# A change to a kernel

A Trainium2 kernel in raw Bass. Each change is traced through the code before it is run; then its result is given, and at the end why.

## The inputs

The reference program's inputs, by name, type and shape:

~~~text
x: float32 [128, 128, 128]
adj: float32 [128, 128, 128]
L0_gnn_Wq: float32 [128, 128]
L0_gnn_bq: float32 [128]
L0_gnn_Wk: float32 [128, 128]
L0_gnn_bk: float32 [128]
L0_gnn_Wv: float32 [128, 128]
L0_gnn_bv: float32 [128]
L0_gnn_Wo: float32 [128, 128]
L0_gnn_bo: float32 [128]
L0_ffn_Wr: float32 [128, 8]
L0_ffn_W1s: float32 [128, 512]
L0_ffn_b1s: float32 [512]
L0_ffn_W2s: float32 [512, 128]
L0_ffn_b2s: float32 [128]
L0_ffn_W1p: float32 [8, 128, 512]
L0_ffn_b1p: float32 [8, 512]
L0_ffn_W2p: float32 [8, 512, 128]
L0_ffn_b2p: float32 [8, 128]
~~~

## The kernel

This version passes the check below. Parts that the changes do not touch are left out, as marked.

~~~python
from contextlib import ExitStack
import concourse.bass as bass
from concourse import mybir
ALU = mybir.AluOpType
ACT = mybir.ActivationFunctionType
AX_X = mybir.AxisListType.X
F32 = mybir.dt.float32
U32 = mybir.dt.uint32
I32 = mybir.dt.int32
F16 = mybir.dt.float16
BF16 = mybir.dt.bfloat16
P = 128
NT = 128
GT = 4
NG = NT // GT
H = 8
HD = 16
VW = 2 * HD
HH = H // 2
NEG = -9000000000000000.0
EPS = 1e-5
E = 8
EA = E + 1
FC = 4
F = FC * P
TOP = 2
SHARED = E
UT = GT * P
WHOLE = TOP * NT * P // UT - E
HALF = UT // 2
NU = WHOLE + (TOP * NT * P - WHOLE * UT) // HALF + E
ROW = P + 2
REGION = NT * P + UT
assert REGION % P == 0 and (E - 1) * REGION // P + NT <= 2048
BLANK = E * REGION
SENT = NG - 5
KEPT = SENT + 2
SCALE_COLS = (NT + 1) * E
XS = 64.0
WS = 64.0
HS = 16.0
def attention_phase(nc, ctx, d, x_res, x_rows, row_words, logits, rt, row_sent, xT_dram, slots_dram):
    def sb(name, shape, dt=F32):
        return ctx.enter_context(nc.sbuf_tensor(name, shape, dt))
    def ps(name, shape, dt=F32):
        return ctx.enter_context(nc.psum_tensor(name, shape, dt))
    def sem(name):
        return ctx.enter_context(nc.semaphore(name))
# ... lines 49 to 52 left out
    wq, wk, wv, wo = (sb(n, [P, P]) for n in ("wq", "wk", "wv", "wo"))
    wr = sb("wr", [P, E])
    wr64 = sb("wr64", [P, E])
    wr16 = sb("wr16", [P, 2, E], F16)
    cols = sb("cols", [P, 3])
    parity = sb("parity", [P, 2])
    eq = sb("eq", [P, GT, E])
    key = sb("key", [P, GT])
    pick = rt.pick
    count = pick[:, :, GT]
    qb = sb("qb", [P, 1])
    kb = sb("kb", [P, 2])
    bv_mat = sb("bv_mat", [P, P])
    bo_rows = sb("bo_rows", [P, P])
    out_bias = sb("out_bias", [P, P])
    adj = sb("adj", [P, 2, GT, P])
    negmask = sb("negmask", [P, 2, GT, P], BF16)
    xn = sb("xn", [P, GT, P])
    xnT = sb("xnT", [P, GT * P])
    QT = sb("QT", [P, 2, GT * P])
    KT = sb("KT", [P, 2, 2, GT * P])
    V = sb("V", [P, 2, GT, H, VW])
    probs = sb("probs", [P, 2, H, P])
    pT = sb("pT", [P, 2, H, P])
    oT = sb("oT", [P, 2, P])
    attn = sb("attn", [P, 2, GT, H, HD])
    attnT = sb("attnT", [P, GT * P])
    xc2 = sb("xc2", [P, GT, P])
    x16 = sb("x16", [P, GT, 2, P], F16)
    xT = sb("xT", [P, 2, 2, GT * P], F16)
    bn1 = sb("bn1", [P, GT, 6])
    mv1 = sb("mv1", [P, 2, GT, 2])
    rs1 = sb("rs1", [P, 2, GT])
    bn2 = sb("bn2", [P, GT, 6])
    mv2 = sb("mv2", [P, GT, 2])
    ve1 = sb("ve1", [P, GT])
    ve2 = sb("ve2", [P, GT])
    half = sb("half", [P, GT])
    rs2s = sb("rs2s", [P, GT])
    smax = sb("smax", [P, H])
    turn = sb("turn_dve", [P, 1])
    rden = sb("rden", [P, H])
    S = ps("S", [P, 4, 512])
    PT = ps("PT", [P, HH, P])
    OD = ps("OD", [P, 512])
    ON = ps("ON", [P, 512])
    M0 = ps("M0", [P, 512])
    M16 = M0[:, :].bitcast(F16).rearrange("p (a t) -> p a t", a=2)
    S_heads = S[:, :, 0:2 * P].rearrange("p r (e k) -> p r e k", e=2)
    RANK = ON[:, H * VW:H * VW + GT * E].rearrange("p (j e) -> p j e", e=E)
    ON_heads = ON[:, 0:H * VW].rearrange("p (h c) -> p h c", h=H)
    consts = sem("consts")
    prep = sem("prep")
    bias_ps = sem("bias_ps")
    x_loaded = [sem("x_loaded0"), sem("x_loaded1")]
    adj_loaded = [sem("adj_loaded0"), sem("adj_loaded1")]
    names = ["bn1_done", "aggr1", "xn_ready", "mask_ready", "bias_added", "xT_ps", "xT_sb", "q_ps", "q_sb",
             "k_ps", "k_sb", "v_ps", "v_sb", "aT_ps", "aT_sb", "out_ps", "x2_done", "bn2_done", "aggr2", "rs1_done", "rs2_done", "ve1_done", "ve2_done", "rows_kept", "xc1_done", "xc2_done",
             "xs2_done", "hi_done", "split_done", "x2T_ps", "x2T_sb", "lg_ps", "lg_sb",
             "top_done", "eq_done", "keyed", "key_done", "pick_done", "rest_done", "rank_ps", "counted", "slot_terms", "slot_ready",
             "s_ps", "max_done", "sub_done", "exp_done", "pt_ps", "pt_sb", "pv_ps", "o_sb", "on_ps", "rec_done", "norm_done"]
    s = {n: sem(n) for n in names}
    def wait(eng, name, count):
        if not (isinstance(count, int) and count <= 0):
            eng.wait_ge(s[name], count)
    def set_up(eng, g):
        if not isinstance(g, int):
            eng.wait_ge(prep, 4)
    def has(g, off=0, n=NG):
        return not isinstance(g, int) or 0 <= g - off < n
    M0_ORDER = [("aT", 2, "aT_sb"), ("lg", 4, "lg_sb"), ("out", 2, "x2_done"), ("xT", -1, "xT_sb"),
                ("Q", -1, "q_sb"), ("K", -1, "k_sb"), ("V", -1, "v_sb"), ("x2T", 3, "x2T_sb")]
    def m0_free(pe, task, g):
        at = [t[0] for t in M0_ORDER].index(task)
        while True:
            at -= 1
            if at < 0:
                at, g = len(M0_ORDER) - 1, g - 1
                if isinstance(g, int) and g < -1:
                    return
            _, off, emptied = M0_ORDER[at]
            if has(g, off):
                wait(pe, emptied, g - off + 1)
                return
    ids_set = sem("ids_set")
    scan_steps = sem("scan_steps")
    xT_stored = [sem("xT_stored0"), sem("xT_stored1")]
    NCONST = 13
    distance = probs[:, :, :, :].rearrange("p b h k -> p (b h k)").bitcast(I32)[:, 0:SCALE_COLS]
    phase = pT[:, :, :, :].rearrange("p b h k -> p (b h k)").bitcast(I32)[:, 0:SCALE_COLS]
    nc_block = ctx.enter_context(nc.Block())
    @nc_block.sync
    def _(sp):
        for dst, src in ((ident[:], d["ident"]), (parity[:], d["parity"]), (wq[:], d["Wq"]), (wk[:], d["Wk"]),
                         (wv[:], d["Wv"]), (wo[:], d["Wo"]), (wr[:], d["Wr"]),
                         (cols[:, 0:1], d["bq"].unsqueeze(1)), (cols[:, 1:2], d["bk"].unsqueeze(1)),
                         (cols[:, 2:3], d["bv"].unsqueeze(1)),
                         (bo_rows[:], d["bo"].unsqueeze(0).to_broadcast([P, P])),
                         (rt.keys[:], d["rank_key"].unsqueeze(0).to_broadcast([P, E])),
                         (xc2[:, 0], d["before"])):
            sp.dma_start(dst, src).then_inc(consts, 16)
        def load_x(g, q):
            if not isinstance(g, int) or g >= 2:
                sp.wait_ge(x_loaded[q], g // 2 * 16 if isinstance(g, int) else (g - q) * 8)
            sp.dma_start(x_res[:, bass.ds(g * GT, GT), :],
                         d["x"][bass.ds(g * GT, GT)].rearrange("b t c -> t b c")).then_inc(x_loaded[q], 16)
        def load_adj(g, q):
            wait(sp, "mask_ready", g - 1)
            sp.dma_start(adj[:, q], d["adj"][bass.ds(g * GT, GT)].rearrange("b t c -> t b c")).then_inc(adj_loaded[q], 16)
        def store_xT(g, q):
            wait(sp, "x2T_sb", g + 1)
            sp.dma_start(xT_dram[bass.ds(g, 1)].rearrange("o p a t -> p o a t"),
                         xT[:, q].unsqueeze(1)).then_inc(xT_stored[q], 16)
        def keep_rows(g):
            wait(sp, "split_done", g + 1)
            sp.dma_start(x_rows[:, bass.ds(g * GT, GT), 0:2 * P], x16[:].rearrange("p j a c -> p j (a c)"))\
                .then_inc(s["rows_kept"], 16)
        load_x(0, 0)
        load_adj(0, 0)
# ... lines 172 to 194 left out
        for g in range(NG - 6, NG):
            store_xT(g, g % 2)
            if g + 1 < NG:
                keep_rows(g + 1)
        sp.wait_ge(s["rows_kept"], 16 * NG)
        sp.wait_ge(xT_stored[0], 16 * NG // 2)
        sp.wait_ge(xT_stored[1], 16 * NG // 2)
# ... lines 202 to 216 left out
    def _(pool):
# ... lines 218 to 224 left out
        def norm1(g, q):
            wait(pool, "aggr1", g + 1)
            wait(pool, "xT_ps", g)
            pool.tensor_scalar(ve1[:], mv1[:, q, :, 1], EPS, None, ALU.add).then_inc(s["ve1_done"], 1)
            wait(pool, "ve1_done", g + 1)
            pool.tensor_tensor(rs1[:, q], ve1[:], half[:], ALU.pow).then_inc(s["rs1_done"], 1)
            xg = x_res[:, bass.ds(g * GT, GT), :]
            pool.wait_ge(s["rs1_done"], 1)
            pool.tensor_tensor(xn[:], xg, mv1[:, q, :, 0:1].to_broadcast([P, GT, P]),
                               ALU.subtract).then_inc(s["xc1_done"], 1)
            wait(pool, "rs1_done", g + 1)
            wait(pool, "xc1_done", g + 1)
            pool.tensor_tensor(xn[:], xn[:], rs1[:, q].unsqueeze(2).to_broadcast([P, GT, P]),
                               ALU.mult).then_inc(s["xn_ready"], 1)
            set_up(pool, g)
            wait(pool, "xn_ready", g + 1)
# ... lines 241 to 244 left out
        def split(g):
            wait(pool, "aggr2", g + 1)
            wait(pool, "split_done", g)
            pool.tensor_scalar(ve2[:], mv2[:, :, 1], EPS, 1.0 / (XS * XS), ALU.add, ALU.mult).then_inc(s["ve2_done"], 1)
            wait(pool, "ve2_done", g + 1)
            pool.tensor_tensor(rs2s[:], ve2[:], half[:], ALU.pow).then_inc(s["rs2_done"], 1)
            pool.tensor_tensor(xc2[:], x_res[:, bass.ds(g * GT, GT), :], mv2[:, :, 0:1].to_broadcast([P, GT, P]),
                               ALU.subtract).then_inc(s["xc2_done"], 1)
            wait(pool, "rs2_done", g + 1)
            wait(pool, "xc2_done", g + 1)
            pool.tensor_tensor(xc2[:], xc2[:], rs2s[:].unsqueeze(2).to_broadcast([P, GT, P]),
                               ALU.mult).then_inc(s["xs2_done"], 1)
            set_up(pool, g)
            wait(pool, "x2T_ps", g)
            wait(pool, "rows_kept", 16 * g)
            wait(pool, "xs2_done", g + 1)
            pool.tensor_copy(x16[:, :, 0], xc2[:]).then_inc(s["hi_done"], 1)
            wait(pool, "hi_done", g + 1)
            pool.tensor_tensor(x16[:, :, 1], xc2[:], x16[:, :, 0], ALU.subtract).then_inc(s["split_done"], 1)
        def mask(g, q):
            pool.wait_ge(adj_loaded[q], (g // 2 + 1) * 16)
            wait(pool, "s_ps", (g - 1) * GT)
            pool.tensor_scalar(negmask[:, q], adj[:, q], 0.0, NEG, ALU.is_le, ALU.mult).then_inc(s["mask_ready"], 1)
        def scatter(g, j, paced=None):
            if paced is not None and paced < NT:
                wait(pool, "s_ps", paced + 1)
            wait(pool, "slot_ready", g + 1)
            wait(pool, "rows_kept", 16 * (g + 1))
            if g:
                pool.wait_ge(row_sent[j], 16 * g)
            pool.indirect_dma_start(slots_dram, bass.IndirectOffsetOnAxis(ap=rt.pair_slot[:, g * GT + j, 0:1], axis=0),
                                    row_words[:, g * GT + j, :], None).then_inc(row_sent[j], 16)
# ... lines 277 to 281 left out
        for g in range(NG + 3):
            late = has(g, 5) and g < NG
            if late:
                scatter(g - 5, 0, g * GT)
            if has(g, -1):
                mask(g + 1, (g + 1) % 2)
            if late:
                scatter(g - 5, 1, g * GT + 1)
            if has(g, -2):
                norm1(g + 2, g % 2)
            if late:
                scatter(g - 5, 2)
            if has(g, 2):
                split(g - 2)
            if late:
                scatter(g - 5, 3)
    @nc_block.vector
    def _(dve):
        dve.wait_ge(consts, 16 * NCONST)
        dve.wait_ge(prep, 4)
        dve.tensor_scalar(wr64[:], wr[:], WS, None, ALU.mult).then_inc(prep, 1)
        dve.tensor_scalar(bv_mat[:], ones[:], cols[:, 2:3], None, ALU.mult).then_inc(prep, 1)
        dve.tensor_scalar(qb[:], cols[:, 0:1], 0.25, None, ALU.mult).then_inc(prep, 1)
        dve.tensor_scalar(kb[:], parity[:], cols[:, 1:2], None, ALU.mult).then_inc(prep, 1)
        dve.wait_ge(prep, 8)
        dve.tensor_copy(wr16[:, 0], wr64[:]).then_inc(prep, 1)
        dve.wait_ge(prep, 9)
        dve.tensor_tensor(wr16[:, 1], wr64[:], wr16[:, 0], ALU.subtract).then_inc(prep, 1)
        dve.wait_ge(ids_set, 1)
        dve.tensor_scalar(phase, distance, E - 1, None, ALU.bitwise_and).then_inc(scan_steps, 1)
        dve.wait_ge(scan_steps, 1)
        dve.tensor_scalar(rt.later[:], phase, 0.0, None, ALU.is_equal).then_inc(scan_steps, 1)
        dve.wait_ge(scan_steps, 2)
        dve.scalar_tensor_tensor(out=rt.later[:], in0=distance, scalar=float(E), in1=rt.later[:],
                                 op0=ALU.is_ge, op1=ALU.mult).then_inc(scan_steps, 1)
        dve.tensor_copy(rt.before[:], xc2[:, 0]).then_inc(scan_steps, 1)
        dve.memset(rt.ones[:], 1.0).then_inc(scan_steps, 1)
        dve.tensor_scalar(rt.base[:], rt.keys[:], -float(REGION), float(E * REGION), ALU.mult, ALU.add).then_inc(scan_steps, 1)
        dve.wait_ge(scan_steps, 6)
        dve.tensor_scalar(count[:, 0], rt.base[:], 1.0 / P, None, ALU.mult).then_inc(s["counted"], 1)
        dve.wait_ge(bias_ps, 1)
        dve.tensor_tensor(out_bias[:], M0[:, 0:P], bo_rows[:], ALU.add).then_inc(prep, 1)
        def stats1(g, q):
            set_up(dve, g)
            dve.wait_ge(x_loaded[q], (g // 2 + 1) * 16 if isinstance(g, int) else (g - q) * 8 + 16)
            wait(dve, "xn_ready", g - 1)
            wait(dve, "aggr1", g)
            for j in range(GT):
                last = dve.bn_stats(bn1[:, j, :], x_res[:, g * GT + j, :])
            last.then_inc(s["bn1_done"], 1)
        def gather1(g, q):
            wait(dve, "bn1_done", g + 1)
            if not isinstance(g, int):
                dve.memset(turn[:], 0.0)
            for j in range(GT):
                last = dve.bn_aggr(mv1[:, q, j, :], bn1[:, j, :])
            last.then_inc(s["aggr1"], 1)
        def residual(g):
            wait(dve, "out_ps", g + 1)
            wait(dve, "bias_added", g + 1)
            xg = x_res[:, bass.ds(g * GT, GT), :]
            dve.tensor_tensor(xg, M0[:, :].rearrange("p (j c) -> p j c", j=GT), xg, ALU.add).then_inc(s["x2_done"], 1)
        def stats2(g):
            set_up(dve, g)
            wait(dve, "x2_done", g + 1)
            wait(dve, "aggr2", g)
            for j in range(GT):
                last = dve.bn_stats(bn2[:, j, :], x_res[:, g * GT + j, :])
            last.then_inc(s["bn2_done"], 1)
        def gather2(g):
            set_up(dve, g)
            wait(dve, "bn2_done", g + 1)
            wait(dve, "xs2_done", g)
            for j in range(GT):
                last = dve.bn_aggr(mv2[:, j, :], bn2[:, j, :])
            last.then_inc(s["aggr2"], 1)
        def normalise(t, g, q, j):
            wait(dve, "on_ps", t + 1)
            wait(dve, "norm_done", t)
            dve.reciprocal(rden[:], ON_heads[:, :, HD]).then_inc(s["rec_done"], 1)
            wait(dve, "rec_done", t + 1)
            if j == 0:
                wait(dve, "aT_ps", g - 1)
            dve.tensor_tensor(attn[:, q, j], ON_heads[:, :, 0:HD], rden[:].unsqueeze(2).to_broadcast([P, H, HD]),
                              ALU.mult).then_inc(s["norm_done"], 1)
        def softmax_shift(t, b):
            wait(dve, "s_ps", t + 1)
            wait(dve, "sub_done", t)
            dve.tensor_reduce(smax[:].rearrange("p (r e) -> p r e", e=2), S_heads, AX_X, ALU.max).then_inc(s["max_done"], 1)
            wait(dve, "max_done", t + 1)
            wait(dve, "pt_ps", 2 * (t - 1))
            dve.tensor_tensor(probs[:, b].rearrange("p (r e) k -> p r e k", e=2), S_heads,
                              smax[:].rearrange("p (r e) -> p r e", e=2).unsqueeze(3).to_broadcast([P, 4, 2, P]),
                              ALU.subtract).then_inc(s["sub_done"], 1)
        def choose(g, q):
            set_up(dve, g)
            lg = logits[:, bass.ds(g * GT, GT), :]
            top = rt.top1[:, bass.ds(g * GT, GT)]
            keys = rt.keys[:].unsqueeze(1).to_broadcast([P, GT, E])
            wait(dve, "lg_sb", g + 1)
            dve.tensor_reduce(top, lg, AX_X, ALU.max).then_inc(s["top_done"], 1)
            set_up(dve, g)
            wait(dve, "top_done", g + 1)
            dve.tensor_tensor(eq[:], lg, top.unsqueeze(2).to_broadcast([P, GT, E]), ALU.is_equal).then_inc(s["eq_done"], 1)
            wait(dve, "eq_done", g + 1)
            dve.tensor_tensor(eq[:], eq[:], keys, ALU.mult).then_inc(s["keyed"], 1)
            wait(dve, "keyed", g + 1)
            dve.tensor_reduce(key[:], eq[:], AX_X, ALU.max).then_inc(s["key_done"], 1)
            wait(dve, "key_done", g + 1)
            dve.tensor_tensor(pick[:, q, 0:GT], key[:].unsqueeze(2).to_broadcast([P, GT, E]), keys,
                              ALU.is_equal).then_inc(s["pick_done"], 1)
            set_up(dve, g)
            wait(dve, "pick_done", g + 1)
            dve.scalar_tensor_tensor(out=lg, in0=pick[:, q, 0:GT], scalar=-3.0e38, in1=lg,
                                     op0=ALU.mult, op1=ALU.add).then_inc(s["rest_done"], 1)
        def place(g, q, turned):
            wait(dve, "rank_ps", g + 1)
            wait(dve, "on_ps", turned)
            dve.tensor_tensor(eq[:], RANK, pick[:, q, 0:GT], ALU.mult).then_inc(s["slot_terms"], 1)
            with nc.allow_low_precision(reason="whole numbers up to 2048"):
                dve.tensor_reduce(count[:, 1 - q], pick[:, q].rearrange("p j e -> p e j"), AX_X, ALU.add).then_inc(s["counted"], 1)
            set_up(dve, g)
            wait(dve, "slot_terms", g + 1)
            with nc.allow_low_precision(reason="whole numbers below 2 ** 24"):
                dve.tensor_reduce(rt.pair_slot[:, bass.ds(g * GT, GT), 0], eq[:], AX_X, ALU.add).then_inc(s["slot_ready"], 1)
        def step(g, q):
            if isinstance(g, int) and g == -1:
                stats1(0, 0)
                gather1(0, 0)
                stats1(1, 1)
                gather1(1, 1)
                return
            for j in range(GT):
                t = g * GT + j
                if j == 0 and has(g, -2):
                    stats1(g + 2, q)
                if j == 2 and has(g, 2):
                    stats2(g - 2)
                if has(t, 0, NT):
                    softmax_shift(t, j % 2)
                if j == 1 and has(g, 2):
                    residual(g - 2)
                if j == 3 and has(g, 4):
                    place(g - 4, q, min(t - 2, NT) if isinstance(t, int) else t - 2)
                if has(t, 3, NT):
                    normalise(t - 3, g if j == 3 else g - 1, q if j == 3 else 1 - q, (j - 3) % GT)
                if j == 1 and has(g, 4):
                    choose(g - 4, q)
                if j == 0 and has(g, -2):
                    gather1(g + 2, q)
                if j == 2 and has(g, 2):
                    gather2(g - 2)
        pair_blocks(dve, step)
        choose(NG - 1, (NG - 1) % 2)
        place(NG - 1, (NG - 1) % 2, NT)
    @nc_block.scalar
    def _(act):
        act.wait_ge(prep, 8)
        def evac(task, g, q):
            if task == "xT":
                wait(act, "xT_ps", g + 1)
                act.activation(xnT[:], M0[:, :], ACT.Copy).then_inc(s["xT_sb"], 1)
            elif task == "Q":
                wait(act, "q_ps", g + 1)
                act.activation(QT[:, q], M0[:, :], ACT.Identity, bias=qb[:], scale=0.25).then_inc(s["q_sb"], 1)
            elif task == "K":
                wait(act, "k_ps", g + 1)
                act.activation(KT[:, q, 0], M0[:, :], ACT.Identity, bias=kb[:, 0:1], scale=parity[:, 0:1])
                act.activation(KT[:, q, 1], M0[:, :], ACT.Identity, bias=kb[:, 1:2],
                               scale=parity[:, 1:2]).then_inc(s["k_sb"], 1)
            elif task == "V":
                wait(act, "v_ps", g + 1)
                act.activation(V[:, q, :, :, 0:HD].rearrange("p j h c -> p (j h) c"),
                               M0[:, :].rearrange("p (j c) -> p j c", c=HD), ACT.Copy).then_inc(s["v_sb"], 1)
            elif task == "aT":
                wait(act, "aT_ps", g + 1)
                act.activation(attnT[:], M0[:, :], ACT.Copy).then_inc(s["aT_sb"], 1)
            elif task == "x2T":
                wait(act, "x2T_ps", g + 1)
                if not isinstance(g, int) or g >= 2:
                    act.wait_ge(xT_stored[q], g * 8 if q == 0 else (g - 1) * 8)
                act.activation(xT[:, q], M16, ACT.Copy).then_inc(s["x2T_sb"], 1)
            elif task == "lg":
                set_up(act, g)
                wait(act, "lg_ps", g + 1)
                act.activation(logits[:, bass.ds(g * GT, GT), :], M0[:, 0:GT * E].rearrange("p (j e) -> p j e", e=E),
                               ACT.Copy, scale=1.0 / (XS * WS)).then_inc(s["lg_sb"], 1)
        def keep_transposed(t, half):
            wait(act, "pt_ps", 2 * t + half + 1)
            if half == 0:
                wait(act, "pv_ps", t - 1)
            return PT[:, :, :]
        def step(g, q):
            for j in range(GT):
                t = g * GT + j
                b = {0: ("x2T", g - 4, q), 1: ("lg", g - 4, q), 2: ("xT", g + 1, 1 - q), 3: ("K", g + 1, 1 - q)}[j]
                a = {0: ("aT", g - 2, q), 1: None, 2: ("Q", g + 1, 1 - q), 3: ("V", g + 1, 1 - q)}[j]
                if has(b[1]):
                    evac(*b)
                if has(t, 1, NT):
                    act.activation(pT[:, (j - 1) % 2, 0:HH], keep_transposed(t - 1, 0), ACT.Copy).then_inc(s["pt_sb"], 1)
                if a and has(a[1]):
                    evac(*a)
                if has(t, 1, NT):
                    act.activation(pT[:, (j - 1) % 2, HH:H], keep_transposed(t - 1, 1), ACT.Copy).then_inc(s["pt_sb"], 1)
                if has(t, 0, NT):
                    wait(act, "sub_done", t + 1)
                    pr = probs[:, j % 2]
                    act.activation(pr, pr, ACT.Exp).then_inc(s["exp_done"], 1)
                if has(t, 2, NT):
                    wait(act, "pv_ps", t - 1)
                    act.activation(oT[:], OD[:, 0:2 * P].rearrange("p (a t) -> p a t", a=2), ACT.Copy).then_inc(s["o_sb"], 1)
        pair_blocks(act, step)
        evac("x2T", NG - 1, (NG - 1) % 2)
        evac("lg", NG - 1, (NG - 1) % 2)
    @nc_block.tensor
    def _(pe):
        pe.wait_ge(prep, 8)
        pe.matmul(M0[:, 0:P], bv_mat[:], wo[:], start=True, stop=True).then_inc(bias_ps, 1)
        pe.wait_ge(prep, 11)
        def m0_task(task, g, q, step_g):
            if task == "xT":
                wait(pe, "xn_ready", g + 1)
                m0_free(pe, task, step_g)
                for j in range(GT):
                    mm = pe.transpose(M0[:, j * P:(j + 1) * P], xn[:, j], ident[:])
                mm.then_inc(s["xT_ps"], 1)
            elif task in "QK":
                m0_free(pe, task, step_g)
                mm = pe.matmul(M0[:, :], (wq if task == "Q" else wk)[:], xnT[:], start=True, stop=True)
                mm.then_inc(s["q_ps" if task == "Q" else "k_ps"], 1)
            elif task == "V":
                m0_free(pe, task, step_g)
                for j in range(GT):
                    mm = pe.matmul(M0[:, j * P:(j + 1) * P], xnT[:, j * P:(j + 1) * P], wv[:], start=True, stop=True)
                mm.then_inc(s["v_ps"], 1)
            elif task == "aT":
                wait(pe, "norm_done", (g + 1) * GT)
                m0_free(pe, task, step_g)
                for j in range(GT):
                    mm = pe.transpose(M0[:, j * P:(j + 1) * P], attn[:, q, j].rearrange("p h c -> p (h c)"), ident[:])
                mm.then_inc(s["aT_ps"], 1)
            elif task == "out":
                wait(pe, "aT_sb", g + 1)
                m0_free(pe, task, step_g)
                for j in range(GT):
                    mm = pe.matmul(M0[:, j * P:(j + 1) * P], attnT[:, j * P:(j + 1) * P], wo[:], start=True, stop=True)
                mm.then_inc(s["out_ps"], 1)
            elif task == "x2T":
                wait(pe, "split_done", g + 1)
                m0_free(pe, task, step_g)
                for part in range(2):
                    for j in range(GT):
                        mm = pe.transpose(M16[:, part, j * P:(j + 1) * P], x16[:, j, part], ident16[:])
                mm.then_inc(s["x2T_ps"], 1)
            elif task == "lg":
                wait(pe, "x2T_sb", g + 1)
                m0_free(pe, task, step_g)
                for j in range(GT):
                    for n, (a, b) in enumerate(((0, 0), (0, 1), (1, 0))):
                        mm = pe.matmul(M0[:, j * E:(j + 1) * E], xT[:, q, a, j * P:(j + 1) * P],
                                       wr16[:, b], start=n == 0, stop=n == 2)
                mm.then_inc(s["lg_ps"], 1)
        def rank(g, q, tiles):
            wait(pe, "pick_done", g + 1)
            wait(pe, "counted", g + 1)
            wait(pe, "norm_done", tiles)
            pe.matmul(RANK, rt.before[:], pick[:, q, 0:GT], start=True, stop=False)
            pe.matmul(RANK, rt.ones[:], pick[:, q, GT].unsqueeze(1).to_broadcast([P, GT, E]), start=False, stop=False)
            for j in range(GT - 1):
                mm = pe.matmul(RANK[:, j + 1:GT], rt.ones[:], pick[:, q, j].unsqueeze(1).to_broadcast([P, GT - 1 - j, E]),
                               start=False, stop=j == GT - 2)
            mm.then_inc(s["rank_ps"], 1)
        def step(g, q):
            for j in range(GT):
                t = g * GT + j
                tasks = {0: (None, ("aT", g - 2, q), ("lg", g - 4, q)), 1: (None, ("out", g - 2, q), None),
                         2: (("xT", g + 1, 1 - q), ("Q", g + 1, 1 - q), ("K", g + 1, 1 - q)),
                         3: (None, ("V", g + 1, 1 - q), ("x2T", g - 3, 1 - q))}[j]
                if has(t, 0, NT):
                    if j == 0:
                        wait(pe, "k_sb", g + 1)
                        wait(pe, "mask_ready", g + 1)
                    wait(pe, "sub_done", t)
                    for r in range(4):
                        rows = slice(32 * r, 32 * r + 32)
                        pe.matmul(S_heads[:, r], QT[rows, q, j * P:(j + 1) * P], KT[rows, q, :, j * P:(j + 1) * P],
                                  start=True, stop=False)
                    for r in range(4):
                        mm = pe.matmul(S_heads[:, r], identb[:], negmask[:, q, j].unsqueeze(1).to_broadcast([P, 2, P]),
                                       start=False, stop=True)
                    mm.then_inc(s["s_ps"], 1)
                if j == 3 and has(g, 4):
                    rank(g - 4, q, min(t - 3, NT) if isinstance(t, int) else t - 3)
                if tasks[0] and has(tasks[0][1]):
                    m0_task(*tasks[0], g)
                if has(t, 1, NT):
                    wait(pe, "exp_done", t)
                    wait(pe, "pt_sb", 2 * (t - 1))
                    for h in range(HH):
                        mm = pe.transpose(PT[:, h], probs[:, (j - 1) % 2, h], ident[:])
                    mm.then_inc(s["pt_ps"], 1)
                if has(t, 3, NT):
                    wait(pe, "o_sb", t - 2)
                    wait(pe, "norm_done", t - 3)
                    for a in range(2):
                        mm = pe.transpose(ON[:, a * P:(a + 1) * P], oT[:, a], ident[:])
                    mm.then_inc(s["on_ps"], 1)
                if has(tasks[1][1]):
                    m0_task(*tasks[1], g)
                if has(t, 1, NT):
                    wait(pe, "pt_sb", 2 * (t - 1) + 1)
                    for h in range(HH):
                        mm = pe.transpose(PT[:, h], probs[:, (j - 1) % 2, HH + h], ident[:])
                    mm.then_inc(s["pt_ps"], 1)
                if has(t, 2, NT):
                    vq, vj = (q, j - 2) if j >= 2 else (1 - q, j + 2)
                    if vj == 0:
                        wait(pe, "v_sb", g + 1)
                    wait(pe, "pt_sb", 2 * (t - 1))
                    wait(pe, "o_sb", t - 2)
                    for a in range(2):
                        for r in range(HH):
                            mm = pe.matmul(OD[VW * r:VW * r + VW, a * P:(a + 1) * P], V[:, vq, vj, HH * a + r],
                                           pT[:, j % 2, HH * a + r], start=True, stop=True)
                    mm.then_inc(s["pv_ps"], 1)
                if tasks[2] and has(tasks[2][1]):
                    m0_task(*tasks[2], g)
        pair_blocks(pe, step)
        m0_task("lg", NG - 1, (NG - 1) % 2, NG + 3)
        rank(NG - 1, (NG - 1) % 2, NT)
def router_phase(nc, ctx, d, f, rt, logits, row_words, row_sent, xT_dram, slots_dram):
    def sb(name, shape, dt=F32):
        return ctx.enter_context(nc.sbuf_tensor(name, shape, dt))
    def sem(name):
        return ctx.enter_context(nc.semaphore(name))
    CH = 8
    CT = NT // CH
    eq = f.h16[:, 0, 0].rearrange("p c t -> p (c t)").bitcast(F32).rearrange("p (t e) -> p t e", e=E)
    pick2 = f.h16[:, 0, 1, 0:2].rearrange("p c t -> p (c t)").rearrange("p (t e) -> p t e", e=E)
# ... lines 622 to 624 left out
    NB = EA * FC + EA
    bias_rows = sb("bias_rows", [NB, P])
    R = f.Y[:, :].rearrange("p b j c -> p b (j c)")
# ... lines 628 to 641 left out
    def _(sp):
        sp.dma_start(f.hid[:, 0], d["W1s"]).then_inc(w_loaded[0], 16)
        sp.dma_start(f.hid[:, 1].rearrange("p (c d) -> p c d", c=FC),
                     d["W2s"].rearrange("(c p) d -> p c d", p=P)).then_inc(w_loaded[1], 16)
        sp.dma_start(f.ident[:], d["ident"]).then_inc(c_loaded, 16)
        sp.dma_start(bias_rows[0:E * FC], d["b1p"].rearrange("e (c p) -> (e c) p", p=P)).then_inc(c_loaded, 16)
        sp.dma_start(bias_rows[E * FC:EA * FC], d["b1s"].rearrange("(c p) -> c p", p=P)).then_inc(c_loaded, 16)
        sp.dma_start(bias_rows[EA * FC:EA * FC + E], d["b2p"]).then_inc(c_loaded, 16)
        sp.dma_start(bias_rows[EA * FC + E:NB], d["b2s"].unsqueeze(0)).then_inc(c_loaded, 16)
        for u in range(2):
            sp.dma_start(f.xT[:, u].unsqueeze(1), xT_dram[u:u + 1].rearrange("o p a t -> p o a t"))\
                .then_inc(f.xT_ready[u], 16)
    @block.scalar
    def _(act):
        for n, parts in enumerate(shared_parts):
            st = f.hid[:, n]
            act.wait_ge(w_loaded[n], 16)
            act.activation(st, st, ACT.Copy, scale=WS).then_inc(w_scaled, 1)
            act.wait_ge(w_scaled, n + 1)
            act.activation(parts[0], st, ACT.Copy).then_inc(w_hi, 1)
        act.wait_ge(biases_ps, 1)
        act.activation(f.biases[:], f.B6[:, 0:NB], ACT.Copy).then_inc(biases_sb, 1)
        act.wait_ge(diff_ready, 1)
        act.activation(rt.e2[:], diff[:], ACT.Exp).then_inc(exp2_ready, 1)
        act.wait_ge(exp2_ready, 1)
# ... lines 667 to 709 left out
    def _(dve):
        steps = [0]
        def then(ins):
            steps[0] += 1
            ins.then_inc(routed, 1)
            dve.wait_ge(routed, steps[0])
        def wide(v):
            return v.unsqueeze(2).to_broadcast([P, NT, E])
        def over_tiles(v):
            return v.unsqueeze(1).to_broadcast([P, NT, E])
# ... lines 720 to 722 left out
        then(dve.tensor_tensor(eq, logits[:], wide(m2[:]), ALU.is_equal))
        then(dve.tensor_tensor(eq, eq, keys, ALU.mult))
        then(dve.tensor_reduce(key[:], eq, AX_X, ALU.max))
        dve.tensor_tensor(pick2, wide(key[:]), keys, ALU.is_equal).then_inc(pick2_ready, 1)
        dve.wait_ge(counts_ps, 1)
        dve.tensor_copy(counts, chunk_counts.unsqueeze(2).to_broadcast([P, CH, P])).then_inc(counts_sb, 1)
        dve.wait_ge(ranks_ps, 1)
        then(dve.tensor_tensor(eq, R_tiles, pick2, ALU.mult))
        with nc.allow_low_precision(reason="whole numbers below 2 ** 24"):
            then(dve.tensor_reduce(rt.pair_slot[:, :, 1], eq, AX_X, ALU.add))
        then(dve.tensor_copy(rt.tot[:], totals))
class Ffn:
    def __init__(self, nc, ctx, logits):
        def ps(name, shape, dt=F32):
            return ctx.enter_context(nc.psum_tensor(name, shape, dt))
        def sb(name, shape, dt=F32):
            return ctx.enter_context(nc.sbuf_tensor(name, shape, dt))
# ... lines 740 to 756 left out
    def semaphores(self, nc, ctx, kind):
        def sem(name):
            return ctx.enter_context(nc.semaphore(f"{name}_{kind}"))
        self.xT_ready = [sem("xT_ready0"), sem("xT_ready1")]
        self.z_ps, self.gelu_done, self.hi_done, self.lo_done = sem("z_ps"), sem("gelu"), sem("hhi"), sem("hlo")
        self.y_ps, self.y_read, self.took_wait = sem("y_ps"), sem("y_read"), sem("took_wait")
        self.back_ps, self.back_read = sem("back_ps"), sem("back_read")
    def take_wait(self, pool, n):
        if not (isinstance(n, int) and n == 0):
            pool.wait_ge(self.took_wait, n)
        pool.tensor_tensor(self.turn_pool[:, 0:1], self.turn_pool[:, 1:2], self.turn_pool[:, 1:2],
                           ALU.add).then_inc(self.took_wait, 1)
    def hidden(self, pe, u, e, b, w=UT):
        for c in range(FC):
            if not (isinstance(u, int) and u == 0):
                pe.wait_ge(self.gelu_done, u * FC + (c + 1 - FC))
            for n, (k, m) in enumerate(((0, 0), (0, 1), (1, 0))):
                mm = pe.matmul(self.Z[:, c, 0:w], self.w1[:, k, :, c * P:(c + 1) * P][:, e, :], self.xT[:, b, m, 0:w],
                               start=n == 0, stop=n == 2)
            mm.then_inc(self.z_ps, 1)
    def output(self, pe, u, e, b, w=UT):
        pe.wait_ge(self.lo_done, u * FC + FC)
        if not (isinstance(u, int) and u < 2):
            pe.wait_ge(self.y_read, u - 1)
        for c in range(FC):
            for n, (k, m) in enumerate(((0, 0), (0, 1), (1, 0))):
                mm = pe.matmul(self.Yt[:, b, 0:w], self.w2[:, m, :, c][:, e, :], self.h16[:, b, k, c, 0:w],
                               start=c == 0 and n == 0, stop=c == FC - 1 and n == 2)
        mm.then_inc(self.y_ps, 1)
    def back(self, pe, u, b, w=UT):
        pe.wait_ge(self.y_read, u + 1)
        if not (isinstance(u, int) and u == 0):
            pe.wait_ge(self.back_read, u)
        for j in range(w // P):
            mm = pe.transpose(self.B7[:, j * P:(j + 1) * P], self.yT[:, b, j * P:(j + 1) * P], self.ident[:])
        mm.then_inc(self.back_ps, 1)
    def keep_yT(self, dve, u, e, b, w=UT):
        dve.wait_ge(self.y_ps, u + 1)
        if not (isinstance(u, int) and u < 2):
            dve.wait_ge(self.back_ps, u - 1)
        dve.tensor_scalar(self.yT[:, b, 0:w], self.Yt[:, b, 0:w], 1.0 / (HS * WS), self.b2[:, e], ALU.mult,
                          ALU.add).then_inc(self.y_read, 1)
    def activate(self, act, u, e, b, w=UT):
        def hi(c):
            act.wait_ge(self.gelu_done, u * FC + c + 1)
            if c == 0 and not (isinstance(u, int) and u < 2):
                act.wait_ge(self.y_ps, u - 1)
            act.activation(self.h16[:, b, 0, c, 0:w], self.hid[:, c, 0:w], ACT.Copy, scale=HS).then_inc(self.hi_done, 1)
        for c in range(FC):
            act.wait_ge(self.z_ps, u * FC + c + 1)
# ... lines 807 to 810 left out
            else:
                act.activation(self.turn[:], self.b1[:, 0, 0:1], ACT.Copy)
            act.activation(self.hid[:, c, 0:w], self.Z[:, c, 0:w], ACT.Gelu, bias=self.b1[:, e, c:c + 1],
                           scale=1.0 / (XS * WS)).then_inc(self.gelu_done, 1)
        hi(FC - 1)
    def lows(self, dve, u, b, w=UT):
        for c in range(FC):
            dve.wait_ge(self.hi_done, u * FC + c + 1)
            dve.scalar_tensor_tensor(out=self.h16[:, b, 1, c, 0:w], in0=self.hid[:, c, 0:w], scalar=HS,
                                     in1=self.h16[:, b, 0, c, 0:w], op0=ALU.mult, op1=ALU.subtract).then_inc(self.lo_done, 1)
def shared_phase(nc, ctx, d, f, rt, x_res, pair_weight, x_rows, row_words, row_sent, xT_dram, slots_dram):
    def sb(name, shape, dt=F32):
        return ctx.enter_context(nc.sbuf_tensor(name, shape, dt))
    def sem(name):
        return ctx.enter_context(nc.semaphore(name))
    NW = TOP * E
    NS = 4
# ... lines 828 to 831 left out
    FREED = 7
    STAGE = 12
# ... lines 834 to 855 left out
    U = NG
    w_src = [d["W1p"][e] for e in range(E)] + [d["W2p"][e].rearrange("(c p) d -> p c d", p=P) for e in range(E)]
    def w_parts(n):
        return [f.w1[:, k, n] if n < E else f.w2[:, k, n - E].rearrange("p c d -> p (c d)") for k in range(2)]
    def rows_gone(eng):
        for j in range(GT):
            eng.wait_ge(row_sent[j], 16 * (NG + FREED))
# ... lines 863 to 866 left out
        def stage_weight(n):
            if n >= NS:
                sp.wait_ge(w_split, n - NS + 1)
            st = stage[:, n % NS]
            sp.dma_start(st if n < E else st.rearrange("p (c d) -> p c d", c=FC), w_src[n]).then_inc(w_staged[n % NS], 16)
        def blank_rows(at):
            sp.dma_start(slots_dram[bass.ds(at, UT), :].rearrange("(p j) c -> p j c", p=P),
                         blank[:].unsqueeze(1).to_broadcast([P, GT, ROW])).then_inc(blanked, 16)
# ... lines 875 to 897 left out
        def scatter(t, k):
            j = t % GT
            pool.wait_ge(row_sent[j], 16 * (k * NG + t // GT))
            pool.indirect_dma_start(slots_dram, bass.IndirectOffsetOnAxis(ap=rt.pair_slot[:, t, k:k + 1], axis=0),
                                    row_words[:, t, :], None).then_inc(row_sent[j], 16)
# ... lines 903 to 924 left out
        def unit(u, b):
            pe.wait_ge(f.xT_ready[b], u * 8 + 16 if b == 0 else u * 8 + 8)
            f.hidden(pe, u, SHARED, b)
            if not (isinstance(u, int) and u < 1):
                f.output(pe, u - 1, SHARED, 1 - b)
            if not (isinstance(u, int) and u < 2):
                f.back(pe, u - 2, b)
# ... lines 932 to 942 left out
    def _(act):
        def unit(u, b):
            f.activate(act, u, SHARED, b)
        unit(0, 0)
        unit(1, 1)
        with act.Fori(1, U // 2) as r:
            unit(2 * r, 0)
            unit(2 * r + 1, 1)
    @block.vector
    def _(dve):
        steps = [0]
        def then(ins):
            steps[0] += 1
            ins.then_inc(tables, 1)
            dve.wait_ge(tables, steps[0])
        def add(u):
            dve.wait_ge(f.back_ps, u + 1)
            xg = x_res[:, u * GT:(u + 1) * GT, :]
            dve.tensor_tensor(xg, f.B7[:, :].rearrange("p (j c) -> p j c", j=GT), xg, ALU.add).then_inc(f.back_read, 1)
        def weights_of_pairs():
            then(dve.tensor_scalar(den[:], rt.e2[:], 1.0, None, ALU.add))
            then(dve.reciprocal(pair_weight[:, :, 0], den[:]))
            then(dve.tensor_tensor(pair_weight[:, :, 1], rt.e2[:], pair_weight[:, :, 0], ALU.mult))
        def units_of_experts():
            then(dve.tensor_tensor(count[:], rt.tot[:], rt.base[:], ALU.subtract))
# ... lines 968 to 976 left out
            then(dve.tensor_tensor(whole[:, 1:E], upto[:, 1:E], upto[:, 0:E - 1], ALU.subtract))
            then(dve.tensor_scalar(stride[:], whole[:, 0:E], -float(UT), float(REGION), ALU.mult, ALU.add))
            then(dve.scalar_tensor_tensor(out=need[:], in0=whole[:, 0:E], scalar=-float(UT), in1=count[:],
                                          op0=ALU.mult, op1=ALU.add))
            then(dve.tensor_scalar(need[:], need[:], float(HALF - 1), None, ALU.add))
            then(dve.tensor_copy(need_i[:], need[:]))
# ... lines 983 to 987 left out
            then(dve.tensor_tensor(half_stride[:], whole[:, 1:E + 1], whole[:, 0:E], ALU.subtract))
            then(dve.tensor_scalar(half_stride[:], half_stride[:], float(UT), float(REGION), ALU.mult, ALU.add))
            then(dve.scalar_tensor_tensor(out=half_stride[:], in0=need[:], scalar=-float(HALF), in1=half_stride[:],
                                          op0=ALU.mult, op1=ALU.add))
            then(dve.tensor_scalar(first[:, 0:1], whole[:, 0:1], float(UT), -float(WHOLE * HALF), ALU.mult, ALU.add))
            dve.tensor_copy(tail_at[:], rt.tot[0:1]).then_inc(tails_known, 1)
        def table_of_units():
            dve.wait_ge(c_loaded, 32)
            for units, ends, strides in ((slice(0, WHOLE), upto, stride), (slice(WHOLE, NU), last, half_stride)):
# ... lines 997 to 999 left out
                then(dve.tensor_tensor(terms[:, units], passed[:, units], strides[0:1].unsqueeze(1).to_broadcast([1, n, E]),
                                       ALU.mult))
            then(dve.tensor_reduce(expert_f[:], passed, AX_X, ALU.add))
            then(dve.tensor_reduce(start_f[:], terms, AX_X, ALU.add))
# ... lines 1004 to 1006 left out
            for units, rows in ((slice(0, WHOLE), UT), (slice(WHOLE, NU), HALF)):
                then(dve.scalar_tensor_tensor(out=start_f[:, units], in0=unit_ids[:, units], scalar=float(rows),
                                              in1=start_f[:, units], op0=ALU.mult, op1=ALU.add))
            then(dve.tensor_scalar(start_f[:], start_f[:], float(BLANK), None, ALU.min))
            then(dve.tensor_copy(rt.unit_start[:], start_f[:]))
        def split_weight(n):
            hi, lo = w_parts(n)
            dve.wait_ge(w_staged[n % NS], 16 * (n // NS + 1))
            dve.tensor_scalar(hi, stage[:, n % NS], WS, None, ALU.mult).then_inc(w_hi, 1)
            dve.wait_ge(w_hi, n + 1)
            dve.scalar_tensor_tensor(out=lo, in0=stage[:, n % NS], scalar=WS, in1=hi,
                                     op0=ALU.mult, op1=ALU.subtract).then_inc(w_split, 1)
        split = 0
        for u in range(U):
# ... lines 1021 to 1038 left out
def routed_phase(nc, ctx, d, f, x_rows, unit_expert, unit_start, slots_dram, pairs_dram):
    def sem(name):
        return ctx.enter_context(nc.semaphore(name))
    f.semaphores(nc, ctx, "r")
    spare = x_rows[:, :, :].rearrange("p t c -> p (t c)")
    NY = 2
    NIN = 8
    LEAD = 6
# ... lines 1047 to 1057 left out
    U = NU
    def octets(eng, unit):
        for u in range(NIN):
            unit(u, u, UT, UT, UT)
        with eng.Fori(1, WHOLE // NIN) as r:
            for n in range(NIN):
                unit(NIN * r + n, n, UT, UT, UT)
        for n in range(NIN):
            unit(WHOLE + n, n, HALF, HALF if n >= 1 else UT, HALF if n >= 2 else UT)
        with eng.Fori(WHOLE // NIN + 1, NU // NIN) as r:
            for n in range(NIN):
                unit(NIN * r + n, n, HALF, HALF, HALF)
    def turns(u, n, buffers):
        return (u - n) * (16 // buffers)
    def early(u, n=0):
        return isinstance(u, int) and u < n
    @block.sync
    def _(sp):
        def load(u, n, w, w1, w2):
            if not early(u, LEAD):
                sp.wait_ge(f.back_read, u + 1 - LEAD)
            row = sp.value_load(unit_start[0:1, bass.ds(u, 1)], min_val=0, max_val=BLANK)
            sp.dma_start_transpose(f.xT[:, n, :, 0:w], slot_halves[bass.ds(row, w), 0:2 * P]).then_inc(turned[n], 16)
            sp.dma_start(pair_of[n][:, 0:w // P].unsqueeze(2), slots_dram[bass.ds(row, w), P:P + 1].rearrange("(j p) o -> p j o", p=P),
                         allow_slow_non_contiguous=True)\
                .then_inc(numbers_in[n], 16)
        octets(sp, load)
    @block.gpsimd
    def _(pool):
        def send(u, n, w, w1, w2):
            pool.wait_ge(f.back_read, u + 1)
            pool.wait_ge(numbers_in[n], turns(u, n, NIN) + 16)
            f.take_wait(pool, u)
            for j in range(w // P):
                pool.indirect_dma_start(
                    pairs_dram,
                    bass.IndirectOffsetOnAxis(ap=pair_of[n][:, j:j + 1], axis=0),
                    y_sb[n % NY][:, j], None,
                    bounds_check=TOP * NT * P - 1, oob_is_err=False).then_inc(sent[n % NY], 16)
# ... lines 1097 to 1101 left out
        def expert(u):
            return pe.value_load(unit_expert[0:1, bass.ds(u, 1)], min_val=0, max_val=E - 1)
        def unit(u, n, w, w1, w2):
            pe.wait_ge(turned[n], turns(u, n, NIN) + 16)
            f.hidden(pe, u, expert(u), n, w)
            if not early(u, 1):
                f.output(pe, u - 1, expert(u - 1), 1 - n % 2, w1)
            if not early(u, 2):
                f.back(pe, u - 2, n % 2, w2)
# ... lines 1111 to 1115 left out
    def _(act):
        def unit(u, n, w, w1, w2):
            e = act.value_load(unit_expert[0:1, bass.ds(u, 1)], min_val=0, max_val=E - 1)
            f.activate(act, u, e, n % 2, w)
        octets(act, unit)
    @block.vector
    def _(dve):
        def sends_before(u, n, w):
            if w == UT:
                return turns(u, n, NY) * GT
            return turns(WHOLE, 0, NY) * GT + (turns(u, n, NY) - turns(WHOLE, 0, NY)) * (HALF // P)
        def keep_y(u, n, w):
            dve.wait_ge(f.back_ps, u + 1)
            if not early(u, NY):
                dve.wait_ge(sent[n], sends_before(u, n, w))
            dve.tensor_copy(y_sb[n][:, 0:w // P], f.B7[:, 0:w].rearrange("p (j c) -> p j c", c=P)).then_inc(f.back_read, 1)
        def keep_yT(u, b, w):
            e = dve.value_load(unit_expert[0:1, bass.ds(u, 1)], min_val=0, max_val=E - 1)
            f.keep_yT(dve, u, bass.ds(e, 1), b, w)
        def unit(u, n, w, w1, w2):
            f.lows(dve, u, n % 2, w)
            if not early(u, 1):
                keep_yT(u - 1, 1 - n % 2, w1)
            if not early(u, 2):
                keep_y(u - 2, n % NY, w2)
# ... lines 1141 to 1144 left out
def combine_phase(nc, ctx, x_res, pair_weight, pairs_dram, out):
    def sem(name):
        return ctx.enter_context(nc.semaphore(name))
    CT = 8
    NB = 3
    y = ctx.enter_context(nc.sbuf_tensor("y_pairs", [P, NB, TOP, CT, P], F32))
# ... lines 1151 to 1156 left out
    def _(sp):
        for i in range(steps):
            if i >= NB:
                sp.wait_ge(both_added, i - NB + 1)
            for k in range(TOP):
                sp.dma_start(y[:, i % NB, k], pairs[:, k, i * CT:(i + 1) * CT, :]).then_inc(loaded[i % NB], 16)
    @block.scalar
    def _(act):
        for i in range(steps):
            act.wait_ge(both_added, i + 1)
            act.dma_start(out[i * CT:(i + 1) * CT].rearrange("b t c -> t b c"),
                          x_res[:, i * CT:(i + 1) * CT, :]).then_inc(stored, 16)
        act.wait_ge(stored, 16 * steps)
    @block.vector
    def _(dve):
        for i in range(steps):
            dve.wait_ge(loaded[i % NB], 16 * TOP * (i // NB + 1))
            for k in range(TOP):
                if k:
                    dve.wait_ge(first_added, i + 1)
                for t in range(CT):
                    xt = x_res[:, i * CT + t, :]
                    ins = dve.scalar_tensor_tensor(out=xt, in0=y[:, i % NB, k, t],
                                                   scalar=pair_weight[:, i * CT + t, k:k + 1], in1=xt,
                                                   op0=ALU.mult, op1=ALU.add)
                ins.then_inc(both_added if k else first_added, 1)
class Routing:
    def __init__(self, nc, ctx):
        def sb(name, shape, dt=F32):
            return ctx.enter_context(nc.sbuf_tensor(name, shape, dt))
# ... lines 1187 to 1192 left out
        self.before = sb("before16", [P, P], F16)
# ... lines 1194 to 1198 left out
def build(nc, d, out):
    xT_dram = nc.dram_tensor("xT_dram", (NG, P, 2, UT), F16).ap()
    slots_dram = nc.dram_tensor("slots_dram", (BLANK + UT, ROW), U32).ap()
    pairs_dram = nc.dram_tensor("pairs_dram", (TOP * NT * P, P), F32).ap()
    with ExitStack() as whole:
        def sb(name, shape, dt=F32, ctx=whole):
            return ctx.enter_context(nc.sbuf_tensor(name, shape, dt))
        x_res = sb("x_res", [P, NT, P])
        pair_weight = sb("pair_weight", [P, NT, TOP])
        with ExitStack() as mid:
# ... lines 1209 to 1212 left out
            row_sent = [mid.enter_context(nc.semaphore(f"row_sent{i}")) for i in range(GT)]
# ... lines 1214 to 1225 left out
_INS = ["x", "adj"] + ["L0_gnn_" + n for n in ("Wq", "bq", "Wk", "bk", "Wv", "bv", "Wo", "bo")] + \
       ["L0_ffn_" + n for n in ("Wr", "W1s", "b1s", "W2s", "b2s", "W1p", "b1p", "W2p", "b2p")]
def kernel(**inputs):
# ... lines 1229 to 1235 left out
    even = (_np.arange(P) % 32 < HD).astype(_np.float32)
    arrays["parity"] = _np.stack([even, 1 - even], 1)
    arrays["before"] = _np.triu(_np.ones((P, P), _np.float32), 1)
    arrays["unit-ids"] = _np.arange(NU, dtype=_np.float32)
# ... lines 1240 to 1245 left out
    for name, a in arrays.items():
        fed[f"in_{name}_dram"] = a
        d[name.split("_")[-1] if name in _INS else name] = nc.dram_tensor(
            f"in_{name}_dram", a.shape, _mybir.dt.from_np(a.dtype), kind="ExternalInput").ap()
    out = nc.dram_tensor("out_0_dram", (NT, P, P), _mybir.dt.float32, kind="ExternalOutput").ap()
# ... lines 1251 to 1254 left out
~~~

## The check

Each version is built for the chip and then run in the instruction-level simulator with its race detector on. The run must end, and the outputs must be finite and agree with the reference within bounds. A version can fail by a data race, a semaphore race, a deadlock, NaN or inf, wrong values, a read of memory that it has not written, or a refusal by the build. The simulator fills memory that was never written with NaN and refuses most reads of bytes that still belong to an earlier tile.

## Change 1, to the kernel above

~~~diff
--- before.py
+++ after.py
@@ -107,7 +107,7 @@
     x_loaded = [sem("x_loaded0"), sem("x_loaded1")]
     adj_loaded = [sem("adj_loaded0"), sem("adj_loaded1")]
     names = ["bn1_done", "aggr1", "xn_ready", "mask_ready", "bias_added", "xT_ps", "xT_sb", "q_ps", "q_sb",
-             "k_ps", "k_sb", "v_ps", "v_sb", "aT_ps", "aT_sb", "out_ps", "x2_done", "bn2_done", "aggr2", "rs1_done", "rs2_done", "ve1_done", "ve2_done", "rows_kept", "xc1_done", "xc2_done",
+             "k_ps", "k_sb", "k_even", "v_ps", "v_sb", "aT_ps", "aT_sb", "out_ps", "x2_done", "bn2_done", "aggr2", "rs1_done", "rs2_done", "ve1_done", "ve2_done", "rows_kept", "xc1_done", "xc2_done",
              "xs2_done", "hi_done", "split_done", "x2T_ps", "x2T_sb", "lg_ps", "lg_sb",
              "top_done", "eq_done", "keyed", "key_done", "pick_done", "rest_done", "rank_ps", "counted", "slot_terms", "slot_ready",
              "s_ps", "max_done", "sub_done", "exp_done", "pt_ps", "pt_sb", "pv_ps", "o_sb", "on_ps", "rec_done", "norm_done"]
@@ -336,6 +336,9 @@
             for j in range(GT):
                 last = dve.bn_aggr(mv1[:, q, j, :], bn1[:, j, :])
             last.then_inc(s["aggr1"], 1)
+        def keep_K(g, q):
+            wait(dve, "k_ps", g + 1)
+            dve.tensor_scalar(KT[:, q, 0], M0[:, :], parity[:, 0:1], kb[:, 0:1], ALU.mult, ALU.add).then_inc(s["k_even"], 1)
         def residual(g):
             wait(dve, "out_ps", g + 1)
             wait(dve, "bias_added", g + 1)
@@ -410,6 +413,7 @@
                 gather1(0, 0)
                 stats1(1, 1)
                 gather1(1, 1)
+                keep_K(0, 0)
                 return
             for j in range(GT):
                 t = g * GT + j
@@ -417,6 +421,8 @@
                     stats1(g + 2, q)
                 if j == 2 and has(g, 2):
                     stats2(g - 2)
+                if j == 3 and has(g, -1):
+                    keep_K(g + 1, 1 - q)
                 if has(t, 0, NT):
                     softmax_shift(t, j % 2)
                 if j == 1 and has(g, 2):
@@ -446,7 +452,6 @@
                 act.activation(QT[:, q], M0[:, :], ACT.Identity, bias=qb[:], scale=0.25).then_inc(s["q_sb"], 1)
             elif task == "K":
                 wait(act, "k_ps", g + 1)
-                act.activation(KT[:, q, 0], M0[:, :], ACT.Identity, bias=kb[:, 0:1], scale=parity[:, 0:1])
                 act.activation(KT[:, q, 1], M0[:, :], ACT.Identity, bias=kb[:, 1:2],
                                scale=parity[:, 1:2]).then_inc(s["k_sb"], 1)
             elif task == "V":
@@ -512,6 +517,7 @@
                 mm.then_inc(s["q_ps" if task == "Q" else "k_ps"], 1)
             elif task == "V":
                 m0_free(pe, task, step_g)
+                wait(pe, "k_even", g + 1)
                 for j in range(GT):
                     mm = pe.matmul(M0[:, j * P:(j + 1) * P], xnT[:, j * P:(j + 1) * P], wv[:], start=True, stop=True)
                 mm.then_inc(s["v_ps"], 1)
@@ -561,6 +567,7 @@
                 if has(t, 0, NT):
                     if j == 0:
                         wait(pe, "k_sb", g + 1)
+                        wait(pe, "k_even", g + 1)
                         wait(pe, "mask_ready", g + 1)
                     wait(pe, "sub_done", t)
                     for r in range(4):
~~~

### Trace

1. The diff, hunk by hunk.
 - `names` gains `k_even`, one more semaphore.
 - DVE gets `keep_K`: it waits on `k_ps`, reads bank M0, `parity` and `kb`, and writes `KT[:, q, 0]`.
 - DVE calls it in step -1 as `keep_K(0, 0)`.
 - DVE calls `keep_K(g + 1, 1 - q)` at j == 3, before `softmax_shift`.
 - ACT loses the activation writing `KT[:, q, 0]`.
 - PE's V task waits on `k_even`.
 - PE's scores at j == 0 wait on `k_even`.

2. Values and operands. The old form was parity·M0 + kb. The new form is `parity[:, 0:1]`, `kb[:, 0:1]`, `ALU.mult, ALU.add`, which is the same affine. Both pointer scalars are F32 [P, 1], and M0 is the only PSUM tensor input. The output is 512 F32 per partition in SBUF. `kb` is written by DVE and counted in `prep`, and DVE waits `prep` 8 then 9 before this. `parity` is covered by `consts`. All of these are legal and written.

3. Counts. `keep_K(0, 0)` brings `k_even` to 1. Step g = 0 handles group 1, giving 2; a middle step g = 60 handles group 61, giving 62. The last, g = 126, handles group 127, giving 128. `has(g, -1)` is false at g = 127. V for group n and scores for group n both ask for n + 1, so the totals agree. DVE alone increments `k_even`. The driver `pair_blocks` is partly left out.

4. Can the start hang? DVE finishes `gather1(1, 1)`, then needs `k_ps` 1. PE in step -1 needs `prep` 11, set by DVE's earlier `out_bias`, and `xn_ready` 1, which follows `aggr1` 1. ACT drains xT and Q without DVE. The printed dependencies ask for nothing later on DVE; Pool's first calls are left out.

5. Can a middle trip hang, g = 60? DVE at t = 243 waits `k_ps` 62 before shifting tile 243. PE issues that K at the end of t = 242.
 - Scores 242 need `sub_done` 242, from DVE at t = 241.
 - xT for 61 needs `x2_done` 59, from `residual(58)` at t = 241, and `xn_ready` 62, which uses statistics from step 59.
 - P transposes need `exp_done` 242, whose subtraction ran at t = 241.
 - The ON transpose needs `norm_done` 239, from t = 241.
 - ACT drains Q before its Exp of 242, whose subtraction DVE has issued anyway.
 Every edge points backwards. At g = 126 the same edges hold with t = 507, so no cycle appears.

6. Is `KT[:, 1 - q, 0]` overwritten too early? At g = 60, group 61 reuses group 59's half. PE issued all scores of 59 before K of 61, and the Trainium skill says matmuls complete in program order. `k_ps` 62 therefore covers those reads. Next readers wait `k_even` 62. This closes.

7. Is M0 rewritten under either reader? The next M0 task after K is V. `m0_free` gives `k_sb` n + 1, and the new line gives `k_even` n + 1. Both reads end before PE writes.

8. Do the two readers meet in the bank? Formerly both K reads were on ACT. Now ACT runs `wait(act, "k_ps", g + 1)` then `act.activation(KT[:, q, 1], M0[:, :], ...)`. DVE runs `wait(dve, "k_ps", g + 1)` then `dve.tensor_scalar(KT[:, q, 0], M0[:, :], ...)`. M0 is [P, 512] F32, 2048 bytes, exactly one bank over all four quadrants. ACT does not wait on `k_even`, and DVE does not wait on `k_sb`. For group 0 both engines are commonly parked on `k_ps` 1: ACT has drained Q and DVE has finished its statistics. One increment releases both.

9. Does read against read matter? The Trainium skill's PSUM page says two engines in the same bank and quadrant at once raise `PSUM_COLLISION`, ScalarE read with VectorE read included, with mostly wrong data returned. Elsewhere the kernel orders such pairs: `place` waits `on_ps` to `turned` although RANK uses columns 256 to 287 and the transposes 0 to 255. No similar line separates the K readers. As bytes alone, two reads do not conflict; the fault is the bank conflict.

10. Remaining places. The KT halves are disjoint for the two writers. One semaphore is a small growth. The removed activation carried no wait or increment, and `k_sb` still counts one per group.

11. Weighing. Counts, values, reuse and progress close. The unordered ACT and DVE reads of bank M0 do not, and arise at group 0 already. The forecast is a PSUM bank conflict, reported as a data race. The doubt is whether the detector treats two reads of one bank as a conflict.

Verdict before the run: it fails with a data race (chance of passing: 39 in 100).

### Result

The version failed with a data race.

~~~text
PsumBankConflict: PSUM bank conflict (core 0): Activation READ(M0) and the earlier DVE READ(M0) both use PSUM bank 7, partitions 0-31, and nothing orders them: the earlier instruction is DVE instruction #31 and engine Activation is only synchronized with DVE instructions through #22.
Prior Instruction I-1942 : DVE TensorScalarPtr wait:S[k_ps]>=1 out=[dt.float32@KT_set:[[2048, 128], [1, 512]]] in=[dt.float32@M0_set:[[512, 128], [1, 512]], dt.float32@parity_set:[[2, 128], [1, 1]], dt.float32@kb_set:[[2, 128], [1, 1]]] op0=AluOpType.mult reverse0=False op1=AluOpType.add reverse1=False apply_transpose=False is_tensor_scalar_addr=False is_scalar_tensor_tensor=False is_tensor_tensor_scan=False negate_second_output=False  update:S[k_even]++1
Current Instruction I-2910 : ACT Activation wait:S[k_ps]>=1 out=[dt.float32@KT_set+512:[[2048, 128], [1, 512]]] in=[dt.float32@M0_set:[[512, 128], [1, 512]], dt.float32@kb_set+1:[[2, 128], [1, 1]], dt.float32@parity_set+1:[[2, 128], [1, 1]], 0] func=ActivationFunctionType.Identity  update:S[k_sb]++1
~~~

## Trying a fix

Step 8 found this: the Activation READ(M0), I-2910, and the DVE READ(M0), I-1942, both start on `k_ps`>=1 and meet in bank 7. A repair must order them; ACT waiting for `k_even` does so, and `k_sb` then covers both reads.

~~~diff
--- before.py
+++ after.py
@@ -453,4 +453,5 @@
             elif task == "K":
                 wait(act, "k_ps", g + 1)
+                wait(act, "k_even", g + 1)
                 act.activation(KT[:, q, 1], M0[:, :], ACT.Identity, bias=kb[:, 1:2],
                                scale=parity[:, 1:2]).then_inc(s["k_sb"], 1)
~~~

`k_even` g + 1 is raised when `keep_K(g, q)` completes, so the ACT read follows the DVE read in every group. The new risk is a cycle: ACT now stands before tile t - 1's first pT copy at j == 3. `keep_K` needs only `k_ps` and DVE work up to j == 2, which rest on earlier ACT copies. V already waited for `k_even`, so little new can stall. Chance of passing: 91 in 100.

The patched version passed the check.

The run confirms that ACT's wait on `k_even` ends the conflict in the simulator and brings no deadlock there; the patched version was not run on a chip. The patch cures the fault. The change keeps its split of K over two engines but gives up the overlap of their reads of M0. PE's V and score waits on `k_even` are now implied by `k_sb` and could go, though no run tried that.

## Why change 1 failed

The deciding rule comes from the Trainium skill's PSUM page: two engines in one bank and quadrant at once collide, ScalarE read with VectorE read included. By that page a real overlap raises `PSUM_COLLISION`, ends with status 1004 and gives mostly wrong data to the readers, so outputs on a chip could be wrong. Before the change, both K reads stood on ACT's own queue.

The trace in hindsight. The forecast was right, and by the real cause. Steps 8 and 9 decided it, and both hold. Steps 3, 5 and 6 use groups and tiles that do not exist: `NT = 128` and `GT = 4` make `NG` 32, so the groups run from 0 to 31 and the tiles from 0 to 127. The last `keep_K` call is at g = 30 with t = 123, for group 31, and brings `k_even` to 32. The waits are written in g, so the totals still agree and the edges carry over to groups in range.

The doubt in step 11, whether two reads of one bank count as a conflict, is settled by the message. The patched version's pass supports the progress and reuse findings of steps 4 to 7 in the simulator. Steps 3 and 4 leaned on the unprinted body of `pair_blocks` and Pool's first calls. Step 8's picture of both engines parked is an estimate of timing; the missing order does not depend on it.

To carry over. When one of several reads of a PSUM bank moves to another engine and the two readers share a 32-partition quadrant of it, check that a semaphore orders them against each other, as well as against the next writer. Disjoint outputs and read-only access do not make the shared quadrant safe.
